# A change to a kernel

A Trainium2 kernel in Tile for eight cores. Each change is traced through the code before it is run; then its result is given, and at the end why.

## The inputs

From the reference program:

~~~python
kernel_name = 'mk_xattn_ffn_d1_seqx_r8_006601'
~~~

The reference program's inputs, by name, type and shape, before any split over the cores:

~~~text
x: bfloat16 [16, 128, 256]
ctx_1024: bfloat16 [16, 128, 128]
fside_BxSx2_0: bfloat16 [16, 128, 2]
L0_xattn_Wq: bfloat16 [256, 256]
L0_xattn_Wkv: bfloat16 [128, 512]
L0_xattn_Wout: bfloat16 [256, 256]
L0_xattn_bout: bfloat16 [256]
L0_ffn_gate_w: bfloat16 [32, 256]
L0_ffn_w_gate_up: bfloat16 [32, 256, 352]
L0_ffn_w_down: bfloat16 [32, 176, 256]
L0_ffn_ws_gate_up: bfloat16 [256, 704]
L0_ffn_ws_down: bfloat16 [352, 256]
~~~

## The kernel

This version passes the check below. Parts that the changes do not touch are left out, as marked.

~~~python
import numpy as np
import concourse.bass as bass
from concourse import mybir
F32 = mybir.dt.float32
BF = mybir.dt.bfloat16
I32 = mybir.dt.int32
AL = mybir.AluOpType
AF = mybir.ActivationFunctionType
AX = mybir.AxisListType
EN = mybir.EngineType
GROUPS = [list(range(8))]
P = 128
EPS = 1e-5
MAGIC = 12582912.0
SCALE = float(1 / np.sqrt(8.0))
BOUND = float(75.0 * np.sqrt(8.0))
def input_shard_spec():
    return {}
FLAG_AT = 0.5
def _bf16_bits(a):
    import ml_dtypes
    return np.asarray(a, dtype=np.float32).astype(ml_dtypes.bfloat16)
def _constants():
    t = np.arange(P)
    eye = np.eye(P, dtype=np.float32)
    ustrict = (t[:, None] < t[None, :]).astype(np.float32)
    ones = np.ones((P, P), np.float32)
    hind = (t[:, None] // 8 == np.arange(16)[None, :]).astype(np.float32)
    iota48 = np.broadcast_to(np.repeat(np.arange(48), 4)[None, :], (P, 192))
    idx2 = np.stack([np.broadcast_to((t + 1)[:, None], (P, 8)), np.broadcast_to(128 * np.arange(8)[None, :], (P, 8))], 2)
    iotat = np.broadcast_to((t + 1)[None, :], (P, P))
    m4 = (((t % 32) // 8)[:, None] == np.arange(4)[None, :]).astype(np.float32)
    early = _bf16_bits(np.concatenate([eye, ones, hind, m4], 1))
    late = _bf16_bits(np.concatenate([ustrict, -1000 * eye, iota48, idx2.reshape(P, 16), iotat], 1))
    zrow = (-1e-20 * np.arange(32)).astype(np.float32)
    frq = np.tile([1.0, 0.01], (P, 1))
    ex = np.zeros((2, 16, 2, 2, P), np.float32)
    for b in range(2):
        for d in range(P):
            ex[:, b * 4 + (d % 8) // 2, b, 0, d] = 1.0
            ex[:, 8 + b * 4 + (d % 8) // 2, b, 1, d] = -1.0 if d % 2 == 0 else 1.0
    f32 = np.concatenate([np.broadcast_to(zrow[None, :], (P, 32)), frq, ((t == 47) | (t == 111))[:, None], (t < 16)[:, None]], 1).astype(np.float32)
    corr = np.broadcast_to((128.0 * np.arange(8))[:, None, None], (8, P, 1)).astype(np.float32).copy()
    return early, late, f32, _bf16_bits(ex.reshape(32, 512)), corr
def kernel(tc, ins, outs):
    nc = tc.nc
    x, ctx, fside = ins["x"], ins["ctx_1024"], ins["fside_BxSx2_0"]
    wq, wkv, wout, bout = (ins["L0_xattn_" + n] for n in ("Wq", "Wkv", "Wout", "bout"))
    gate, wgu, wdn = ins["L0_ffn_gate_w"], ins["L0_ffn_w_gate_up"], ins["L0_ffn_w_down"]
    wsgu, wsdn = ins["L0_ffn_ws_gate_up"], ins["L0_ffn_ws_down"]
    out = outs[0]
    ce, cl, cf, cx, cr = _constants()
    ce_d = nc.inline_tensor(ce, name="c_early")
    cl_d = nc.inline_tensor(cl, name="c_late")
    cf_d = nc.inline_tensor(cf, name="c_f32")
    cx_d = nc.inline_tensor(cx, name="c_rope")
    cr_d = nc.inline_tensor(cr, name="c_core")
    V, S, G, T = nc.vector, nc.scalar, nc.gpsimd, nc.tensor
    with (
        tc.sbuf_pool(name="cst", bufs=1) as cp,
        tc.sbuf_pool(name="wrk", bufs=4) as wp,
        tc.psum_pool(name="pmm", bufs=3) as pmm,
        tc.psum_pool(name="pst", bufs=4) as pst,
        tc.psum_pool(name="pfin", bufs=1) as pfin,
    ):
        def mm(shape=(P, 512), dt=F32):
            return pmm.tile(list(shape), dt, tag="mm", name="mmt")
        def st(shape=(P, 512), dt=F32):
            return pst.tile(list(shape), dt, tag="st", name="stt")
        def sb(shape, dt, name):
            return cp.tile(list(shape), dt, name=name)
        def slow_path():
            wqf, wkvf, wof = sb((P, 2, 256), F32, "z_wq"), sb((P, 512), F32, "z_wkv"), sb((P, 2, 256), F32, "z_wo")
            V.tensor_copy(wqf[:], wqt[:])
            V.tensor_copy(wkvf[:], wkvt[:])
            V.tensor_copy(wof[:], woutt[:])
            wsf, wsdf = sb((P, 2, 704), F32, "z_ws"), sb((88, 4, 256), F32, "z_wsd")
            V.tensor_copy(wsf[:], wsgut[:])
            V.tensor_copy(wsdf[:], wsdnt[:])
            bb = sb((P, 256), BF, "z_bout")
            nc.sync.dma_start(out=bb[:], in_=bout[:].unsqueeze(0).broadcast_to([P, 256]))
            gf, gTf = sb((32, 256), F32, "z_g"), sb((P, 2, 32), F32, "z_gT")
            V.tensor_copy(gf[:], gt[:])
            pg = mm((P, 2, 32))
            for c in range(2):
                T.transpose(pg[:, c, :], gf[:, c * P:(c + 1) * P], idf[0:32, 0:32])
# ... lines 87 to 97 left out
            kM = sb((P, 2, 4, P), F32, "z_kM")
            vf, at = sb((P, 256), F32, "z_v"), sb((P, 256), F32, "z_at")
            mx, sm_, rc = sb((P, 4), F32, "z_mx"), sb((P, 32), F32, "z_sum"), sb((P, 32), F32, "z_rc")
            wq_, wT = sb((P, P), F32, "z_we"), sb((P, P), F32, "z_wT")
# ... lines 102 to 104 left out
            sg, sT = sb((P, 352), F32, "z_sg"), sb((88, 4, P), F32, "z_sT")
            def norm_rows(src, dst):
                V.bn_stats(s6[:], src)
                V.bn_aggr(mv[:], s6[:])
                V.tensor_scalar(ve[:], mv[:, 1:2], EPS, None, AL.add)
                G.tensor_tensor(rs[:], ve[:], epsn[:], AL.pow)
                V.tensor_scalar(dst, src, mv[:, 0:1], rs[:], AL.subtract, AL.mult)
            def transpose2(dst, src):
                p = mm((P, 2, P))
                for c in range(2):
                    T.transpose(p[:, c, :], src[:, c * P:(c + 1) * P], idf[:])
                V.tensor_copy(dst, p[:])
            with tc.For_i(0, 16, 1) as i:
# ... lines 118 to 152 left out
                po = pfin.tile([P, 512], F32, tag="fin", name="z_o")
# ... lines 154 to 167 left out
                V.reciprocal(rc[:], sm_[:])
                V.tensor_tensor(at[:].rearrange("p (h d) -> p h d", d=8), po[:, 0:256].rearrange("p (h d) -> p h d", d=8), rc[:].unsqueeze(2).broadcast_to([P, 32, 8]), AL.mult)
                transpose2(xnT[:], at[:])
                pa = mm((P, 256))
                for c in range(2):
                    T.matmul(pa[:], lhsT=xnT[:, c, :], rhs=wof[:, c, :], start=c == 0, stop=c == 1)
                V.tensor_tensor(x2[:], pa[:], xb[:], AL.add)
                V.tensor_tensor(x2[:], x2[:], bb[:], AL.add)
                norm_rows(x2[:], xn[:])
# ... lines 177 to 220 left out
            io = io48[:, :, 0].unsqueeze(1).broadcast_to([P, 16, 48])
            with tc.For_i(0, 32, 1) as e:
                nc.sync.dma_start(out=wge[:], in_=wgu[bass.ds(e, 1)].rearrange("o (c p) f -> p (o c) f", p=P))
                nc.sync.dma_start(out=wde[:], in_=wdn[bass.ds(e, 1)].rearrange("o (c p) f -> p (o c) f", p=88))
                V.tensor_copy(pe_[:], pos_[:, :, bass.ds(e, 1)].rearrange("p b o -> p (b o)"))
                V.tensor_copy(we_[:], wa[:, :, bass.ds(e, 1)].rearrange("p b o -> p (b o)"))
                V.tensor_tensor(Dz[:], io, pe_[:].unsqueeze(2).broadcast_to([P, 16, 48]), AL.is_equal)
                for c in range(2):
                    pg = mm((P, 48))
                    for b in range(16):
                        T.matmul(pg[:], lhsT=xa[:, b, c * P:(c + 1) * P], rhs=Dz[:, b, :], start=b == 0, stop=b == 15)
                    V.tensor_copy(xgz[:, c, :], pg[:])
                ph = st((88, 4, 48))
                for f in range(4):
                    for c in range(2):
                        T.matmul(ph[:, f, :], lhsT=wge[:, c, f * 88:(f + 1) * 88], rhs=xgz[:, c, :], start=c == 0, stop=c == 1)
                S.activation(sgz[:], ph[:, 0:2, :], AF.Silu)
                V.tensor_tensor(acz[:], sgz[:], ph[:, 2:4, :], AL.mult)
                py = st((48, 256))
                for c in range(2):
                    T.matmul(py[:], lhsT=acz[:, c, :], rhs=wde[:, c, :], start=c == 0, stop=c == 1)
                V.tensor_copy(yz[:], py[:])
                for b in range(16):
                    pt = mm((48, P), BF)
                    T.transpose(pt[:], Dz[:, b, :], idb)
                    V.tensor_copy(DzT[:], pt[:])
                    pa = st((P, 256))
                    T.matmul(pa[:], lhsT=DzT[:], rhs=yz[:], start=True, stop=True)
                    V.scalar_tensor_tensor(acc[:, b, :], pa[:], we_[:, b:b + 1], acc[:, b, :], AL.mult, AL.add)
            V.tensor_copy(xa[:], acc[:])
            nc.sync.dma_start(out=out.rearrange("e s d -> s e d"), in_=xa[:])
        with tc.manual_schedule(engines={EN.PE, EN.Activation, EN.DVE, EN.Pool, EN.SP}):
            pid = nc.sync.partition_id()
            xt, ct, pos = sb((P, 2, 256), BF, "xt"), sb((P, 2, P), BF, "ct"), sb((P, 2, 2), BF, "pos")
            xv = x.rearrange("(two e) s d -> s two e d", two=2)
            cv = ctx.rearrange("(two e) s d -> s two e d", two=2)
            def own(dst, src, b):
                nc.sync.dma_start(out=dst[:, b, :], in_=src[:, b, bass.ds(pid, 1), :].rearrange("s e d -> s (e d)"))
            nc.sync.dma_start(out=pos[:], in_=fside.rearrange("(two e) s d -> s two e d", two=2)[:, :, bass.ds(pid, 1), :].rearrange("s two e d -> s two (e d)"))
            own(xt, xv, 0)
            own(ct, cv, 0)
            ceT = sb((P, 276), BF, "ceT")
            S.dma_start(out=ceT[:], in_=ce_d[:, :])
            cft = sb((P, 36), F32, "cft")
            S.dma_start(out=cft[:], in_=cf_d[:, :])
            wqt = sb((P, 2, 256), BF, "wqt")
            S.dma_start(out=wqt[:], in_=wq.rearrange("(c p) n -> p c n", p=P))
            wkvt = sb((P, 512), BF, "wkvt")
            S.dma_start(out=wkvt[:], in_=wkv[:, :])
            cxt = sb((32, 2, 2, P), BF, "cxt")
            nc.sync.dma_start(out=cxt[:].rearrange("r b c d -> r (b c d)"), in_=cx_d[:, :])
            gt = sb((32, 256), BF, "gt")
            nc.sync.dma_start(out=gt[:], in_=gate[:, :])
            woutt = sb((P, 2, 256), BF, "woutt")
            nc.sync.dma_start(out=woutt[:], in_=wout.rearrange("(c p) n -> p c n", p=P))
            br = sb((1, 256), BF, "br")
            nc.sync.dma_start(out=br[:], in_=bout[:].unsqueeze(0))
            own(xt, xv, 1)
            own(ct, cv, 1)
            NL = cl.shape[1]
            clt = sb((P, NL), BF, "clt")
            nc.sync.dma_start(out=clt[:], in_=cl_d[:, :])
            rcol = sb((P, 1), F32, "rcol")
            nc.sync.dma_start(out=rcol[:], in_=cr_d[bass.ds(pid, 1)].rearrange("e p o -> p (e o)"))
            wsgut = sb((P, 2, 704), BF, "wsgut")
            nc.sync.dma_start(out=wsgut[:], in_=wsgu.rearrange("(c p) f -> p c f", p=P))
            wsdnt = sb((88, 4, 256), BF, "wsdnt")
            nc.sync.dma_start(out=wsdnt[:], in_=wsdn.rearrange("(c p) f -> p c f", p=88))
            wgut = sb((P, 4, 2, 352), BF, "wgut")
            nc.sync.dma_start(out=wgut[:], in_=wgu[bass.ds(pid * 4, 4)].rearrange("e (c p) f -> p e c f", p=P))
            wdnt = sb((88, 4, 2, 256), BF, "wdnt")
            nc.sync.dma_start(out=wdnt[:], in_=wdn[bass.ds(pid * 4, 4)].rearrange("e (c p) f -> p e c f", p=88))
            idb, onesb, hind, m4 = ceT[:, 0:128], ceT[:, 128:256], ceT[:, 256:272], ceT[:, 272:276]
            zt, frq, flm = cft[:, 0:32], cft[:, 32:34], cft[:, 34:36]
            ust, nI = clt[:, 0:128], clt[:, 128:256]
            io48 = clt[:, 256:448].rearrange("p (s e) -> p s e", e=4)
            ix2 = clt[:, 448:464].rearrange("p (b k) -> p b k", k=2)
            iot = clt[:, 464:592]
            warm = sb((P, 512), BF, "warm")
            V.memset(warm[:], 0.0)
            epsn = sb((P, 1), F32, "epsn")
            G.memset(epsn[:], -0.5)
            tka = sb((P, 8, 3), F32, "tka")
            G.memset(tka[:], 0.0)
            tks = sb((P, 3), F32, "tks")
            G.memset(tks[:], 0.0)
            vaug = sb((P, 2, 32, 9), BF, "vaug")
            G.memset(vaug[:], 1.0)
            yall = sb((P, 2, 8, 256), BF, "yall")
            V.memset(yall[:], 0.0)
            dm = sb((1, 1), F32, "dm")
            S.activation(dm[:], warm[0:1, 0:1], AF.Sin)
            ft = [pfin.tile([P, 512], F32, tag="fin", name="warmps"), True]
            def fill(n, w=128, to=None):
                t, flag = (to, True) if to is not None else ft
                for _ in range(n):
                    T.matmul(t[:, 512 - w:512], lhsT=warm[:, 0:128], rhs=warm[:, 0:w], start=flag, stop=flag)
            fill(8, 512)
            wqsw, wksw = sb((P, 2, 256), BF, "wqsw"), sb((P, 256), BF, "wksw")
            def pairswap(ap):
                return ap.rearrange("p (a two) -> p a two", two=2)[:, :, ::-1]
            def pairs(ap):
                return ap.rearrange("p (a two) -> p a two", two=2)
            m4f = sb((P, 4, P), BF, "m4f")
            G.tensor_copy(m4f[:], m4.unsqueeze(2).broadcast_to([P, 4, P]))
            G.tensor_copy(pairs(wqsw[:].rearrange("p c d -> p (c d)")), pairswap(wqt[:].rearrange("p c d -> p (c d)")))
            G.tensor_copy(pairs(wksw[:]), pairswap(wkvt[:, 0:256]))
            idf = sb((P, P), F32, "idf")
            G.tensor_copy(idf[:], idb)
            arg = sb((P, 2, 2, 2, 2), F32, "arg")
            argf = arg[:].rearrange("p c b a f -> p (c b a f)")
            rn, cs = sb((P, 16), F32, "rn"), sb((P, 16), F32, "cs")
            nch = sb((34, 512), BF, "nch")
            km, kml, kmx, qs, qls = [None] * 2, [None] * 2, [None] * 2, [None] * 2, [None] * 2
            wi = sb((P, 8, 6), BF, "wi")
            xT, ctT, mv1, rs1, ctab = [None] * 2, [None] * 2, [None] * 2, [None] * 2, [None] * 2
            pks, pqs, x2ps, x2s, rs2 = [None] * 2, [None] * 2, [None] * 2, [None] * 2, [None] * 2
            x2n = [sb((P, 256), BF, f"x2n{b}") for b in range(2)]
            wt_ = [sb((P, 32, P), BF, f"wt{b}") for b in range(2)]
            def stats1(src, name):
                s6 = sb((P, 6), F32, name + "s")
                V.bn_stats(s6[:], src)
                mv = sb((P, 2), F32, name + "m")
                V.bn_aggr(mv[:], s6[:])
                ve = sb((P, 1), F32, name + "v")
                V.tensor_scalar(ve[:], mv[:, 1:2], EPS, None, AL.add)
                rs = sb((P, 1), F32, name + "r")
                G.tensor_tensor(rs[:], ve[:], epsn[:], AL.pow)
                return mv, rs
            def transposed(src, n, name, pool):
                pt = pool((P, n, P), BF)
                for c in range(n):
                    T.transpose(pt[:, c, :], src[:, c * P:(c + 1) * P], idb)
                r = sb((P, n, P), BF, name)
                S.activation(r[:], pt[:], AF.Copy)
                return r
            def rowsT(w, n, name, pool):
                p1 = pool((n, P), BF)
                T.transpose(p1[:], w[:], idb)
                t1 = sb((n, P), BF, name)
                S.activation(t1[:], p1[:], AF.Copy)
                return t1
            def kproj(b, pk):
                for h in range(2):
                    for c, w in enumerate((wkvt, wksw)):
                        T.matmul(pk[:, (h * 2 + c) * P:(h * 2 + c + 1) * P], lhsT=w[:, h * P:(h + 1) * P], rhs=ctT[b][:, 0, :], start=True, stop=True)
                pks[b] = pk
            def vproj(b, pool):
                pv = pool((P, 256))
                T.matmul(pv[:], lhsT=ctT[b][:, 0, :], rhs=wkvt[:, 256:512], start=True, stop=True)
                S.activation(vaug[:, b, :, 0:8], pv[:].rearrange("p (h d) -> p h d", d=8), AF.Copy)
            def qproj_x(b, pool):
                pq = pool()
                for h in range(2):
                    for s, w in enumerate((wqt, wqsw)):
                        for c in range(2):
                            T.matmul(pq[:, (h * 2 + s) * P:(h * 2 + s + 1) * P], lhsT=w[:, c, h * P:(h + 1) * P], rhs=xT[b][:, c, :], start=(h + s + c) == 0, stop=False)
                pqs[b] = pq
            def qproj_m(b, t1):
                for h in range(2):
                    for s in range(2):
                        T.matmul(pqs[b][:, (h * 2 + s) * P:(h * 2 + s + 1) * P], lhsT=nch[32:34, s * 256 + h * P:s * 256 + (h + 1) * P], rhs=t1[32:34, :], start=False, stop=h + s == 2)
            def table(t1, b, pool, name):
                p2 = pool((P, 2, P))
                for c in range(2):
                    T.matmul(p2[:, c, :], lhsT=cxt[:, b, c, :], rhs=t1[0:32, :], start=True, stop=True)
                r = sb((P, 2, P), F32, name)
                S.activation(r[:], p2[:], AF.Copy)
                return r
            def qsplit(b):
                w = sb((P, 34), BF, f"qw{b}")
                V.tensor_copy(w[:, 32:33], mv1[b][:, 0:1])
                V.tensor_tensor(w[:, 33:34], mv1[b][:, 0:1], w[:, 32:33], AL.subtract)
                V.tensor_scalar(w[:, 0:16], cs[:], rs1[b][:], None, AL.mult)
                V.scalar_tensor_tensor(w[:, 16:32], cs[:], rs1[b][:], w[:, 0:16], AL.mult, AL.subtract)
                return w
            def rope_mul(ps, tab, h):
                tt = wp.tile([P, 2, P], F32, tag="ropet", name="ropet")
                V.tensor_tensor(tt[:], ps[:, h * 256:(h + 1) * 256].rearrange("p (c t) -> p c t", c=2), tab[:], AL.mult)
                return tt
            def rope_add(tt, h, dst, E=V):
                E.tensor_tensor(dst[:, h, :], tt[:, 0], tt[:, 1], AL.add)
            def low_part(E, tt, hi, lo, f32, h):
                E.tensor_tensor(f32[:, h, :], tt[:, 0], tt[:, 1], AL.add)
                E.tensor_tensor(lo[:, h, :], f32[:, h, :], hi[:, h, :], AL.subtract)
            def mask_heads(E, dst, src, h):
                E.tensor_tensor(dst[:, h], src[:, h, :].unsqueeze(1).broadcast_to([P, 4, P]), m4f[:], AL.mult)
            kx, qx = sb((P, 4), F32, "kx"), sb((P, 4), F32, "qx")
            def absmax(dst, b, src):
                V.tensor_reduce(dst[:, b * 2:b * 2 + 2], src[:], AX.X, AL.max, apply_absolute_value=True)
            def terms(b):
                return [(km[b], qs[b])] + ([(km[b], qls[b]), (kml[b], qs[b])] if b == 0 else [])
            def score(b, h, tile, i, n, j):
                kk, qq = terms(b)[n]
                T.matmul(tile[:, j * P:(j + 1) * P], lhsT=kk[32 * i:32 * i + 32, h, j, :], rhs=qq[32 * i:32 * i + 32, h, :], start=n == 0 and j == 0, stop=n == len(terms(b)) - 1 and j == 3, tile_position=(32 * i, 0))
            def scores_par(b, h):
                sts = [st() for _ in range(4)]
                for n in range(len(terms(b))):
                    for j in range(4):
                        for i in range(4):
                            score(b, h, sts[i], i, n, j)
                return sts
            def scores_pair(b, h, i0):
                sts = [st() for _ in range(2)]
                for n in range(len(terms(b))):
                    for j in range(4):
                        for i in range(2):
                            score(b, h, sts[i], i0 + i, n, j)
                return sts
            def exp1(b, h, i, tile):
                hh = h * 16 + i * 4
                S.activation(wt_[b][:, hh:hh + 4, :].rearrange("p h t -> p (h t)"), tile[:], AF.Exp, scale=SCALE)
            ops_, ats, recs, atTs = [None] * 2, [None] * 2, [None] * 2, [None] * 2
            def pv_mm(b, h, rng):
                for i in rng:
                    for j in range(4):
                        hd = h * 16 + i * 4 + j
                        T.matmul(ops_[b][h][:, hd % 16, :], lhsT=wt_[b][:, hd, :], rhs=vaug[:, b, hd, :], start=True, stop=True)
            def norm(b, h):
                hs = slice(h * 16, h * 16 + 16)
                V.reciprocal(recs[b][:, hs], ops_[b][h][:, :, 8])
                V.tensor_tensor(ats[b][:, hs, :], ops_[b][h][:, :, 0:8], recs[b][:, hs].unsqueeze(2).broadcast_to([P, 16, 8]), AL.mult)
            def att_alloc(b, p1):
                dt = F32 if b == 0 else BF
                ops_[b] = [mm((P, 16, 9)), p1((P, 16, 9))]
                ats[b], recs[b], atTs[b] = sb((P, 32, 8), dt, f"at{b}"), sb((P, 32), F32, f"rec{b}"), sb((P, 2, P), BF, f"atT{b}")
            def at_T(b, h, pool=None):
                pt = (pool or mm)((P, P), F32 if b == 0 else BF)
                T.transpose(pt[:], ats[b][:, h * 16:h * 16 + 16, :].rearrange("p h d -> p (h d)"), idf[:] if b == 0 else idb)
                return pt
            def x2_base(b, pa, first):
                T.matmul(pa, lhsT=idb, rhs=xt[:, b, :], start=first, stop=False)
                T.matmul(pa, lhsT=onesb[0:1, :], rhs=br[:], start=False, stop=False)
                x2ps[b] = pa
            def x2_att(b, h):
                T.matmul(x2ps[b], lhsT=atTs[b][:, h, :], rhs=woutt[:, h, :], start=False, stop=h == 1)
            sac = [sb((88, 4, P), BF, f"sac{b}") for b in range(2)]
            def shared_up(xTn, half, tile):
                for n, off in enumerate((0, 352)):
                    for f in range(2):
                        for c in range(2):
                            o = off + (half * 2 + f) * 88
                            T.matmul(tile[0:88, (n * 2 + f) * P:(n * 2 + f + 1) * P], lhsT=wsgut[:, c, o:o + 88], rhs=xTn[:, c, :], start=c == 0, stop=c == 1)
            def shared_silu(b, half, tile):
                sg = sb((88, 256), F32, f"ssg{b}{half}")
                S.activation(sg[:], tile[0:88, 0:256], AF.Silu)
                return sg
            def shared_mul(b, half, tile, sg):
                V.tensor_tensor(sac[b][:, half * 2:half * 2 + 2, :].rearrange("p f t -> p (f t)"), sg[:], tile[0:88, 256:512], AL.mult)
            def shared_down(b, fin, first):
                for f in range(4):
                    T.matmul(fin, lhsT=sac[b][:, f, :], rhs=wsdnt[:, f, :], start=(f == 0 and first), stop=f == 3)
            V.tensor_tensor(arg[:, 1], pos[:].unsqueeze(3).broadcast_to([P, 2, 2, 2]), frq.unsqueeze(1).unsqueeze(1).broadcast_to([P, 2, 2, 2]), AL.mult)
            V.tensor_scalar(arg[:, 0], arg[:, 1], float(np.pi / 2), None, AL.add)
# ... lines 475 to 521 left out
            tq0 = rope_mul(pqs[0], qtab0, 0)
            rope_add(tk1, 1, kh0)
            rope_add(tq0, 0, qh0)
            low_part(V, tq0, qh0, ql0, q32, 0)
            vproj(0, mm)
            fill(2, 256)
            low_part(G, tk1, kh0, kl0, k32, 1)
            mask_heads(G, kml[0], kl0, 1)
            s0 = scores_par(0, 0)
            tq1 = rope_mul(pqs[0], qtab0, 1)
            mask_heads(V, km[0], kh0, 1)
            rope_add(tq1, 1, qh0)
            low_part(V, tq1, qh0, ql0, q32, 1)
            for i in range(4):
                exp1(0, 0, i, s0[i])
            pgc = mm((P, 2, 32))
            kproj(1, mm())
            for c in range(2):
                T.matmul(pgc[:, c, :], lhsT=idb, rhs=gtT[:, c, :], start=c == 0, stop=False)
                for d in range(2):
                    T.matmul(pgc[:, c, :], lhsT=onesb, rhs=gtm[:, d, :], start=False, stop=c + d == 2)
            pw = mm((P, 2, 2, P), BF)
            for a in range(2):
                for c in range(2):
                    T.transpose(pw[:, c, a, :], woutt[:, a, c * P:(c + 1) * P], idb)
            fill(3, 256)
            s1 = scores_pair(0, 1, 0)
            pbt = mm((P, 2, 2), BF)
            for c in range(2):
                T.transpose(pbt[:, c, 0:1], br[:, c * P:(c + 1) * P], idb[0:1, 0:1])
            fb = pfin.tile([P, 512], F32, tag="fin", name="lgx2")
            lg, pa0 = fb[:, 0:32], fb[:, 128:384]
            ft[0], ft[1] = fb, False
            x2_base(0, pa0, True)
            exp1(0, 1, 0, s1[0])
            exp1(0, 1, 1, s1[1])
            gcT, gch, gcl = sb((P, 2, 32), F32, "gcT"), sb((P, 2, 32), BF, "gch"), sb((P, 2, 32), BF, "gcl")
            V.tensor_copy(gcT[:], pgc[:])
            V.tensor_copy(gch[:], pgc[:])
            G.tensor_tensor(gcl[:], gcT[:], gch[:], AL.subtract)
            woT = sb((P, 2, 2, P), BF, "woT")
            V.tensor_copy(woT[:], pw[:])
            bTb, bT = sb((P, 2, P), BF, "bTb"), sb((P, 2), BF, "bT")
            mv1[1], rs1[1] = stats1(xt[:, 1, :], "ln11")
            kh1, qh1 = sb((P, 2, P), BF, "kh1"), sb((P, 2, P), BF, "qh1")
            km[1] = sb((P, 2, 4, P), BF, "km1")
            kmx[1], qs[1] = kh1, qh1
            tk0 = rope_mul(pks[1], ktab1, 0)
            tk1 = rope_mul(pks[1], ktab1, 1)
            s1 += scores_pair(0, 1, 2)
            exp1(0, 1, 2, s1[2])
            exp1(0, 1, 3, s1[3])
            V.tensor_copy(bT[:], pbt[:, :, 0])
            V.tensor_copy(bTb[:], bT[:].unsqueeze(2).broadcast_to([P, 2, P]))
            qw1 = qsplit(1)
            rope_add(tk0, 0, kh1, G)
            rope_add(tk1, 1, kh1, G)
            for h in range(2):
                mask_heads(G, km[1], kh1, h)
            G.tensor_copy(wi[:, :, 0:2], ix2)
            att_alloc(0, st)
            for i, g in enumerate((gch, gcl)):
                for j, w in enumerate((xT[0], bTb)):
                    for c in range(2):
                        T.matmul(lg, lhsT=w[:, c, :], rhs=g[:, c, :], start=False, stop=False)
            pv_mm(0, 0, range(4))
            norm(0, 0)
            wgh, wgl = sb((P, 2, 32), BF, "wgh"), sb((P, 2, 32), BF, "wgl")
            pw2 = st((P, 2, 32))
            for a in range(2):
                for i, g in enumerate((gch, gcl)):
                    for c in range(2):
                        T.matmul(pw2[:, a, :], lhsT=woT[:, c, a, :], rhs=g[:, c, :], start=(i + c + a) == 0, stop=(i + c + a) == 3)
            V.tensor_copy(wgh[:], pw2[:])
            V.tensor_tensor(wgl[:], pw2[:], wgh[:], AL.subtract)
            fill(2, 128)
            pv_mm(0, 1, range(1))
            fill(2, 128)
            pv_mm(0, 1, range(1, 2))
            fill(3, 128)
            sel = sb((P, 32), F32, "sel")
            V.tensor_copy(sel[:], zt)
            x2all = sb((P, 2, 8, P), BF, "x2all")
            iotm = sb((P, P, 8), BF, "iotm")
            mall, wall = sb((P, 8, 4), BF, "mall"), sb((P, 8, 4), BF, "wall")
            oall = [sb((P, 8, 256), BF, f"oall{b}") for b in range(2)]
            with tc.collective(replica_groups=GROUPS, shared_outs=[x2all[:], mall[:], wall[:], tka[:], yall[:], oall[0][:], oall[1][:]], sems=11) as cc:
                sx0, sx1, sm, sw, stk, sy0, sy1, so1a, so1b, so0a, so0b = cc.sems
                atL = sb((P, 2, P), BF, "atL")
                pv_mm(0, 1, range(2, 3))
                pts = [at_T(0, 0, st)]
                fill(3, 128)
                pv_mm(0, 1, range(3, 4))
                norm(0, 1)
                p1 = mm((34, P), BF)
                T.transpose(p1[:], qw1[:], idb)
                fill(4, 128)
                fill(3, 128)
                pts.append(at_T(0, 1, st))
                qt1 = sb((34, P), BF, "qtT1")
                S.activation(qt1[:], p1[:], AF.Copy)
                for h in range(2):
                    S.activation(atTs[0][:, h, :], pts[h][:], AF.Copy)
                    V.tensor_tensor(atL[:, h, :], pts[h][:], atTs[0][:, h, :], AL.subtract)
                pq1 = mm()
                qtab1 = table(qt1, 1, mm, "qtab1")
                for h in range(2):
                    for a, w in ((atTs[0], wgh), (atTs[0], wgl), (atL, wgh)):
                        T.matmul(lg, lhsT=a[:, h, :], rhs=w[:, h, :], start=False, stop=False)
                for h in range(2):
                    x2_att(0, h)
                qproj_x(1, lambda: pq1)
                qproj_m(1, qt1)
                vproj(1, mm)
                tq0 = rope_mul(pqs[1], qtab1, 0)
                rope_add(tq0, 0, qh1, G)
                s2 = scores_par(1, 0)
                gmx, g8, t8 = sb((P, 8), F32, "gmx"), sb((P, 8), F32, "g8"), sb((P, 8), F32, "t8")
                k8, mk = sb((P, 8), I32, "k8"), sb((P, 32), BF, "mk")
                lgv = lg.rearrange("p (g e) -> p g e", e=4)
                V.tensor_reduce(gmx[:], lgv, AX.X, AL.max)
                s6 = sb((P, 6), F32, "ln20s")
                V.bn_stats(s6[:], pa0)
                V.max(g8[:], gmx[:])
                mv2, ve2, rs2[0] = sb((P, 2), F32, "ln20m"), sb((P, 1), F32, "ln20v"), sb((P, 1), F32, "ln20r")
                V.bn_aggr(mv2[:], s6[:])
                V.tensor_scalar(k8[:], gmx[:], g8[:, 2:3], None, AL.is_ge)
                V.tensor_scalar(ve2[:], mv2[:, 1:2], EPS, None, AL.add)
                V.copy_predicated(sel[:].rearrange("p (g e) -> p g e", e=4), k8[:].unsqueeze(2).broadcast_to([P, 8, 4]), lgv)
                G.tensor_tensor(rs2[0][:], ve2[:], epsn[:], AL.pow)
                V.max(t8[:], sel[:])
                V.tensor_scalar(mk[:], sel[:], t8[:, 5:6], None, AL.is_ge)
                cc.remote_dma_broadcast_einops(mall[:], mk[:], remote_sem=sm, rearrange="R p (S f) -> S p R f")
                x2s[0] = sb((P, 256), F32, "x2_0")
                for c in range(2):
                    V.tensor_scalar(x2n[0][:, c * P:(c + 1) * P], pa0[:, c * P:(c + 1) * P], mv2[:, 0:1], rs2[0][:], AL.subtract, AL.mult)
                    cc.remote_dma_broadcast_einops(x2all[:, c], x2n[0][:, c * P:(c + 1) * P], remote_sem=(sx0, sx1)[c], repeat="R p f -> S p R f")
                tq1 = rope_mul(pqs[1], qtab1, 1)
                rope_add(tq1, 1, qh1, G)
                nb, es, er = sb((P, 1), F32, "nb"), sb((P, 1), F32, "es"), sb((P, 1), F32, "er")
                ew, wg = sb((P, 32), F32, "ew"), sb((P, 32), BF, "wg")
                V.tensor_scalar(nb[:], t8[:, 0:1], rs2[0][:], -1.0, AL.mult, AL.mult)
                exp1(1, 0, 0, s2[0])
                exp1(1, 0, 1, s2[1])
                S.activation(x2s[0][:], pa0, AF.Copy)
                S.activation(ew[:], sel[:], AF.Exp, bias=nb[:], scale=rs2[0][:], accum_out=es[:])
                cc.wait_inc(sm, 16, acquire=[mall[:]])
                pp_ = mm()
                fill(7, 256, pp_)
                pp = pp_[:, 0:32].rearrange("p (b e) -> p b e", e=4)
                T.matmul(pp, lhsT=ust, rhs=mall[:], start=True, stop=False)
                T.matmul(pp, lhsT=nI, rhs=mall[:], start=False, stop=False)
                for b in range(7):
                    T.matmul(pp[:, b + 1:8, :], lhsT=onesb, rhs=mall[:, b, :].unsqueeze(1).broadcast_to([P, 7 - b, 4]), start=False, stop=b == 6)
                s3 = scores_pair(1, 1, 0)
                exp1(1, 0, 2, s2[2])
                exp1(1, 0, 3, s2[3])
                x2nT0 = transposed(x2n[0], 2, "x2nT0", mm)
                for i in range(2):
                    exp1(1, 1, i, s3[i])
                fin0 = pfin.tile([P, 512], F32, tag="fin", name="fin0")
                psm = sb((P, 8, 4), BF, "psm")
                V.tensor_scalar(psm[:], pp, 1000.0, None, AL.add)
                D = sb((P, 8, 48, 4), BF, "D")
                for b in range(0, 8, 2):
                    V.tensor_tensor(D[:, b:b + 2], io48.unsqueeze(1).broadcast_to([P, 2, 48, 4]), psm[:, b:b + 2].unsqueeze(2).broadcast_to([P, 2, 48, 4]), AL.is_equal)
                    if b == 6:
                        V.reciprocal(er[:], es[:])
                        V.tensor_scalar(wg[:], ew[:], er[:], 8.0, AL.mult, AL.mult)
                        cc.remote_dma_broadcast_einops(wall[:], wg[:], remote_sem=sw, rearrange="R p (S f) -> S p R f")
                cc.wait_inc(sx0, 16, acquire=[x2all[:, 0]])
                cc.wait_inc(sx1, 16, acquire=[x2all[:, 1]])
                cc.wait_inc(sw, 16, acquire=[wall[:]])
                G.tensor_copy(wi[:, :, 2:6], wall[:])
                G.tensor_copy(iotm[:], iot.unsqueeze(2).broadcast_to([P, P, 8]))
                pgx = [mm(), mm()]
                xg = sb((P, 2, 192), BF, "xg")
                def gather(c):
                    for b in range(8):
                        T.matmul(pgx[c][:, 0:192], lhsT=x2all[:, c, b, :], rhs=D[:, b].rearrange("p s e -> p (s e)"), start=b == 0, stop=b == 7)
                gather(0)
                gather(1)
# ... lines 704 to 718 left out
                def slot_rows(rng):
                    for b in rng:
                        T.matmul(pwi[0:6, 0:192], lhsT=wi[:, b, :], rhs=D[:, b].rearrange("p s e -> p (s e)"), start=b == 0, stop=b == 7)
# ... lines 722 to 730 left out
                                T.matmul(pe[:, sd, f, :], lhsT=wgut[:, e, c, f * 88:(f + 1) * 88], rhs=xs[:, c, :, e], start=c == 0, stop=c == 1)
                    pes.append(pe)
                    sg = sb((88, 2, 2, 48), F32, f"esg{pr}")
                    S.activation(sg[:], pe[:, :, 0:2, :], AF.Tanh, scale=0.5)
                    if pr == 0:
                        exp1(1, 1, 3, s3[3])
                    sgs.append(sg)
                slot_rows(range(4, 8))
                wis = sb((6, 48, 4), BF, "wis")
                S.activation(wis[:].rearrange("p s e -> p (s e)"), pwi[0:6, 0:192], AF.Copy)
                ptk = st()
                def expert_act(pr):
                    V.scalar_tensor_tensor(sgs[pr][:], sgs[pr][:], 1.0, pes[pr][:, :, 0:2, :], AL.add, AL.mult)
                    V.tensor_tensor(ac[:, pr], sgs[pr][:], pes[pr][:, :, 2:4, :], AL.mult)
                def expert_down(pr):
                    py = st()
                    for sd in range(2):
                        for kc in range(2):
                            T.matmul(py[64 * sd:64 * sd + 48, 0:256], lhsT=ac[:, pr, sd, kc, :], rhs=wdnt[:, pr * 2 + sd, kc, :], start=kc == 0, stop=kc == 1, tile_position=(0, 64 * sd))
                    pys.append(py)
                def expert_out(pr):
                    V.tensor_scalar(yt[0:48, pr, :], pys[pr][0:48, 0:256], wsl[0:48, pr:pr + 1], None, AL.mult)
                    S.activation(yt[64:112, pr, :], pys[pr][64:112, 0:256], AF.Copy, scale=wsl[64:112, pr:pr + 1])
                    for o0 in (0, 64):
                        cc.remote_dma_broadcast_einops(yall[o0:o0 + 48, pr], yt[o0:o0 + 48, pr], remote_sem=(sy0, sy1)[pr], repeat="R p f -> S p R f")
                expert_act(0)
                expert_down(0)
                for pr in range(2):
                    for sd in range(2):
                        T.matmul(ptk[64 * sd:64 * sd + 48, pr * 6:pr * 6 + 6], lhsT=wis[:, :, pr * 2 + sd], rhs=idb[0:6, 0:6], start=True, stop=True, tile_position=(0, 64 * sd))
                T.matmul(ptk[0:16, 16:20], lhsT=hind, rhs=kq[:], start=True, stop=True)
                ptk3 = ptk[:, 0:12].rearrange("p (q k) -> p q k", k=6)
                expert_act(1)
                for sd in range(2):
                    V.tensor_copy(wsl[64 * sd:64 * sd + 48, :], ptk[64 * sd:64 * sd + 48, 2 + sd:18 + sd].rearrange("p (q k) -> p q k", k=8)[:, :, 0])
                expert_down(1)
                for o0 in (0, 64):
                    V.tensor_reduce(tks[o0:o0 + 48, 0:2], ptk3[o0:o0 + 48, :, 0:2], AX.X, AL.add)
                V.tensor_reduce(kqm[:], ptk[0:16, 16:20], AX.X, AL.max)
                V.tensor_scalar(tks[0:16, 2:3], kqm[:], BOUND, None, AL.is_le)
                for o0 in (0, 64):
                    cc.remote_dma_broadcast_einops(tka[o0:o0 + 48], tks[o0:o0 + 48], remote_sem=stk, repeat="R p f -> S p R f")
                for h in range(2):
                    pv_mm(1, h, range(4))
                expert_out(0)
                expert_out(1)
                up0 = [st(), st()]
                shared_up(x2nT0, 0, up0[0])
                shared_up(x2nT0, 1, up0[1])
                for h in range(2):
                    norm(1, h)
                    pt = at_T(1, h)
                    S.activation(atTs[1][:, h, :], pt[:], AF.Copy)
                S.activation(dm[:], warm[0:1, 0:1], AF.Silu)
                sg0 = [shared_silu(0, half, up0[half]) for half in range(2)]
                cc.wait_inc(stk, 32, acquire=[tka[:]])
                cc.wait_inc(sy0, 32, acquire=[yall[:, 0]])
                cc.wait_inc(sy1, 32, acquire=[yall[:, 1]])
                rel = sb((P, 2, 8), BF, "rel")
                DT = sb((P, 2, P, 8), BF, "DT")
                def dt(pr, g):
                    V.tensor_tensor(DT[:, pr, g * 64:g * 64 + 64, :], iotm[:, g * 64:g * 64 + 64, :], rel[:, pr, :].unsqueeze(1).broadcast_to([P, 64, 8]), AL.is_equal)
                def combine(pr):
                    for r in range(8):
                        T.matmul(fin0[:, 0:256], lhsT=DT[:, pr, :, r], rhs=yall[:, pr, r, :], start=(pr + r == 0), stop=False)
                V.tensor_scalar(rel[:], tka[:, :, 0:2].rearrange("p r a -> p a r"), rcol[:], None, AL.subtract)
                for pr in range(2):
                    for g in range(2):
                        dt(pr, g)
                pa1 = mm((P, 256))
                x2_base(1, pa1[:], True)
                x2_att(1, 0)
                x2_att(1, 1)
                mv3, rs2[1] = stats1(pa1[:], "ln21")
                V.tensor_scalar(x2n[1][:], pa1[:], mv3[:, 0:1], rs2[1][:], AL.subtract, AL.mult)
                shared_mul(0, 0, up0[0], sg0[0])
                shared_mul(0, 1, up0[1], sg0[1])
                x2s[1] = sb((P, 256), F32, "x2_1")
                S.activation(x2s[1][:], pa1[:], AF.Copy)
                ft[0], ft[1] = mm(), True
                fill(4, 256)
                combine(0)
                combine(1)
                x2nT1 = transposed(x2n[1], 2, "x2nT1", mm)
                shared_down(0, fin0[:, 0:256], False)
                of0 = sb((P, 256), BF, "of0")
                V.tensor_tensor(of0[:], fin0[:, 0:256], x2s[0][:], AL.add)
                for p0, sem in ((0, so0a), (64, so0b)):
                    cc.remote_dma_broadcast_einops(oall[0][p0:p0 + 64], of0[p0:p0 + 64], remote_sem=sem, repeat="R p f -> S p R f")
                fl = sb((P, 8, 3), BF, "fl")
                V.tensor_scalar(fl[:, :, 0:2], tka[:, :, 0:2], 0.0, flm[:, 0:1], AL.is_equal, AL.mult)
                V.tensor_scalar(fl[:, :, 2], tka[:, :, 2], 1.0, flm[:, 1:2], AL.is_lt, AL.mult)
                up1 = [st(), st()]
                shared_up(x2nT1, 0, up1[0])
                shared_up(x2nT1, 1, up1[1])
                pfl = mm((1, 24))
                T.matmul(pfl[:], lhsT=onesb[:, 0:1], rhs=fl[:], start=True, stop=True)
                th1 = [shared_silu(1, half, up1[half]) for half in range(2)]
                for half in range(2):
                    shared_mul(1, half, up1[half], th1[half])
                fin1 = mm((P, 256))
                shared_down(1, fin1[:], True)
                of1 = sb((P, 256), BF, "of1")
                V.tensor_tensor(of1[:], fin1[:], x2s[1][:], AL.add)
                for p0, sem in ((0, so1a), (64, so1b)):
                    cc.remote_dma_broadcast_einops(oall[1][p0:p0 + 64], of1[p0:p0 + 64], remote_sem=sem, repeat="R p f -> S p R f")
                flf, fli = sb((1, 1), F32, "flf"), sb((1, 1), I32, "fli")
                V.tensor_reduce(flf[:], pfl[:], AX.X, AL.max)
                V.tensor_scalar(fli[:], flf[:], FLAG_AT, None, AL.is_ge)
                cc.wait_inc(so0a, 16, acquire=[oall[0][0:64]])
                cc.wait_inc(so0b, 16, acquire=[oall[0][64:128]])
                cc.wait_inc(so1a, 16, acquire=[oall[1][0:64]])
                cc.wait_inc(so1b, 16, acquire=[oall[1][64:128]])
            ov = out.rearrange("(two e) s d -> s two e d", two=2)
            for p0 in (0, 64):
                nc.sync.dma_start(out=ov[p0:p0 + 64, 0], in_=oall[0][p0:p0 + 64])
            for p0 in (0, 64):
                nc.sync.dma_start(out=ov[p0:p0 + 64, 1], in_=oall[1][p0:p0 + 64])
            flag = nc.values_load(fli[0:1, 0:1], min_val=0, max_val=1)
        with tc.If(flag > 0):
            slow_path()
~~~

## The check

Each version is built for the chip and then run in the instruction-level simulator with its race detector on. The run must end, and the outputs must be finite and agree with the reference within bounds. A version can fail by a data race, a semaphore race, a deadlock, NaN or inf, wrong values, a read of memory that it has not written, or a refusal by the build. The simulator fills memory that was never written with NaN and refuses most reads of bytes that still belong to an earlier tile. Tile gives a tile its slot at its first write; tiles of one tag take their slots in the order in which the code first writes them, while other ready work may be reordered; a deadlock over slots is found when the kernel is built. The race detector takes semaphore waits and drains, with what follows from them, as order. Queue order serves between TensorE's matmuls and transposes, except in the row-tile case below; on another engine it does not order a compute instruction's write after an earlier compute instruction's read, whatever the distance. It also counts as data races, when nothing orders them, two engines on one PSUM bank and 32-partition quadrant, reads included; two matmuls from different row tiles of one tiling mode into one bank and quadrant; and two Pool instructions in which different Q7 cores both read or both write the same 16 partitions, the cores being counted from each operand's start partition. A wait on an engine's compute instruction covers its earlier compute instructions. Most reads of SBUF or PSUM bytes last written under another tensor's name are refused, padding included.

## Change 1, to the kernel above

~~~diff
--- before.py
+++ after.py
@@ -1,3 +1,4 @@
+from concourse.libnrt import PhysicalAddress, get_dma_mask_from_physical, logical_to_physical_core_id
 import numpy as np
 import concourse.bass as bass
 from concourse import mybir
@@ -605,8 +606,8 @@
             iotm = sb((P, P, 8), BF, "iotm")
             mall, wall = sb((P, 8, 4), BF, "mall"), sb((P, 8, 4), BF, "wall")
             oall = [sb((P, 8, 256), BF, f"oall{b}") for b in range(2)]
-            with tc.collective(replica_groups=GROUPS, shared_outs=[x2all[:], mall[:], wall[:], tka[:], yall[:], oall[0][:], oall[1][:]], sems=11) as cc:
-                sx0, sx1, sm, sw, stk, sy0, sy1, so1a, so1b, so0a, so0b = cc.sems
+            with tc.collective(replica_groups=GROUPS, shared_outs=[x2all[:], mall[:], wall[:], tka[:], yall[:], oall[0][:], oall[1][:]], sems=9) as cc:
+                sx0, sx1, sm, sw, stk, sy0, sy1, so0, so1 = cc.sems
                 atL = sb((P, 2, P), BF, "atL")
                 pv_mm(0, 1, range(2, 3))
                 pts = [at_T(0, 0, st)]
@@ -813,10 +814,18 @@
                 combine(1)
                 x2nT1 = transposed(x2n[1], 2, "x2nT1", mm)
                 shared_down(0, fin0[:, 0:256], False)
+                def to_first(b, src, sem):
+                    for arm in tc.SwitchCoreId([EN.Pool]):
+                        r = arm.logical % 8
+                        first = logical_to_physical_core_id(arm.logical - r, arm.node_id_4)
+                        at = PhysicalAddress.from_phys(first, node_id=arm.node_id_4)
+                        mask = get_dma_mask_from_physical(arm.pa.phys, at.phys)
+                        cc.remote_dma(oall[b][:, r], src[:], remote_sem=sem, pid=at.pnc, routing_id=at.rid, dma_engine_mask=mask)
+                        if r == 0:
+                            cc.wait_inc(sem, 96, acquire=[oall[b][:]])
                 of0 = sb((P, 256), BF, "of0")
                 V.tensor_tensor(of0[:], fin0[:, 0:256], x2s[0][:], AL.add)
-                for p0, sem in ((0, so0a), (64, so0b)):
-                    cc.remote_dma_broadcast_einops(oall[0][p0:p0 + 64], of0[p0:p0 + 64], remote_sem=sem, repeat="R p f -> S p R f")
+                to_first(0, of0, so0)
                 fl = sb((P, 8, 3), BF, "fl")
                 V.tensor_scalar(fl[:, :, 0:2], tka[:, :, 0:2], 0.0, flm[:, 0:1], AL.is_equal, AL.mult)
                 V.tensor_scalar(fl[:, :, 2], tka[:, :, 2], 1.0, flm[:, 1:2], AL.is_lt, AL.mult)
@@ -832,15 +841,10 @@
                 shared_down(1, fin1[:], True)
                 of1 = sb((P, 256), BF, "of1")
                 V.tensor_tensor(of1[:], fin1[:], x2s[1][:], AL.add)
-                for p0, sem in ((0, so1a), (64, so1b)):
-                    cc.remote_dma_broadcast_einops(oall[1][p0:p0 + 64], of1[p0:p0 + 64], remote_sem=sem, repeat="R p f -> S p R f")
+                to_first(1, of1, so1)
                 flf, fli = sb((1, 1), F32, "flf"), sb((1, 1), I32, "fli")
                 V.tensor_reduce(flf[:], pfl[:], AX.X, AL.max)
                 V.tensor_scalar(fli[:], flf[:], FLAG_AT, None, AL.is_ge)
-                cc.wait_inc(so0a, 16, acquire=[oall[0][0:64]])
-                cc.wait_inc(so0b, 16, acquire=[oall[0][64:128]])
-                cc.wait_inc(so1a, 16, acquire=[oall[1][0:64]])
-                cc.wait_inc(so1b, 16, acquire=[oall[1][64:128]])
             ov = out.rearrange("(two e) s d -> s two e d", two=2)
             for p0 in (0, 64):
                 nc.sync.dma_start(out=ov[p0:p0 + 64, 0], in_=oall[0][p0:p0 + 64])
~~~

### Trace

1. The hunks in order.
 - An import of `PhysicalAddress`, `get_dma_mask_from_physical` and `logical_to_physical_core_id`.
 - The collective takes `sems=9`. `so0a, so0b, so1a, so1b` become `so0, so1`; the shared outputs stay.
 - A helper `to_first` on Pool, with one arm per core. It sends a [128, 256] BF tile to `oall[b][:, r]` of the group's first core, and core r = 0 alone waits for 96. The call `to_first(0, of0, so0)` replaces two half broadcasts.
 - `to_first(1, of1, so1)` replaces the other two.
 - Four waits of 16 over `oall` are removed.
 - The output DMAs after the collective are untouched. No PSUM bank or pool tag changes.

2. Names and counts. The new unpack lists `sx0, sx1, sm, sw, stk, sy0, sy1, so0, so1`, which is nine names for `sems=9`. No printed line still uses `so0a`, `so0b`, `so1a` or `so1b`: the four waits and both broadcast loops went together. This closes.

3. Shapes. `oall[b]` is (P, 8, 256) BF, so `oall[b][:, r]` is [128, 256], 512 bytes per partition. `of0` and `of1` are (P, 256) BF. Source and destination agree for r = 0, 3 and 7. Eight senders fill indices 0 to 7 on the first core, with disjoint destinations. Both ends are SBUF, legal for DMA.

4. Semaphore arithmetic. Is 96 the full total? In the old code one broadcast from each of eight senders is met at 16, so each sender gives 2 per destination. `stk` has two broadcasts per sender and waits for 32, which agrees. This fits sixteen engines shared among eight destinations, each posting +1; the Trainium skill's page "DMA: Bandwidth & Descriptors" says each participating engine's last descriptor is an ordered +1. The new `remote_dma` carries `dma_engine_mask=mask`, so its contribution can follow the size of the mask. A total of 96 over eight senders is 12 on average, for instance four senders with 16 engines and four with 8. If each gave 16, the total would be 128, and 96 would be met by six senders. The mask helper's body is not printed, and the Trainium skill does not say how many engines it selects. The number is consistent with routes of two widths and cannot be refuted here.

5. Deadlock. On core 0, Pool issues its own send before waiting on `so0`. Core 5 sends in its arm and does not wait. Do the other cores need something from core 0 after that wait? Their `of0` depends on `tka` and `yall`. Core 0 sent those in `expert_out` and in the `tks` broadcast, earlier in its Pool stream. Their `of1` depends only on local work after the same exchanges. Core 0 meets `so1` later in the same way. No cycle appears.

6. Source lifetime. `of0` and `of1` live in `cst` with bufs=1 and have no later writer. A send still reading them meets no overwrite. The two waits use different semaphores, so half 0 cannot fill the count of half 1.

7. The first core's readers. After the collective, `nc.sync.dma_start(out=ov[p0:p0 + 64, 0], in_=oall[0][p0:p0 + 64])` reads all eight rank rows. Core 0 acquired `oall[b][:]` in its arm, so the data have landed there if 96 is the full count. Tile has the Pool access to order SP behind.

8. The other cores. Who writes `oall` on core 1? Before the change every sender broadcast with `repeat="R p f -> S p R f"`, so each core received eight rows. Now the destination is always `at.pnc`, derived from `arm.logical - r`, which for core 1 is core 0. Core 1's own `oall[0][:, 1]` is not written either, since its send lands in core 0's SBUF. No memset of `oall` is among the printed lines, and an omitted one could supply only placeholder values, not the result. Cores 4 and 7 fare the same.

9. The read on those cores. The four output DMAs sit outside `to_first`, outside any `SwitchCoreId` and after the collective, so all eight cores run them. On core 1, `in_=oall[0][0:64]` reads 8 × 256 BF elements per partition that nothing has written. The old broadcasts closed exactly this, together with the removed waits. The memory holds the simulator's NaN filling, and that would go to core 1's `out`. `slow_path` would rewrite `out` only when `flag > 0`; for ordinary inputs the flag is expected to be 0, so it does not rescue those cores.

10. Could this be harmless? Only if neither the reads nor the outputs of cores 1 to 7 count. The check requires finite outputs and names a read of unwritten memory as a failure. The form of the change suggests only the first core's output was meant to matter, which leaves a real chance of a pass.

11. Weighing. Names, shapes, deadlock order and source lifetime close. The count of 96 stays plausible but unproved. The unwritten `oall` on seven cores is met on every schedule, at the first output DMA after the collective. The forecast is a read of never-written memory, with NaN in those cores' outputs as the nearby alternative symptom.

Verdict before the run: it reads memory that it has not written, or goes out of bounds (chance of passing: 42 in 100).

### Result

The version read memory that it had not written, or went out of bounds.

~~~text
concourse.bass_interp.WorkerFailure: Worker process crashed during simulation: 2 (exit code 1), 3 (exit code 1), 4 (exit code 1), 5 (exit code 1), 6 (exit code 1), 7 (exit code 1)
Worker 2 raised RuntimeError: Attempt to read data for sbuf tensor oall0_570 (id: 102) accessed memory that's uninitialized
(The other workers' errors are in this exception's `raised`, and on stderr.)
~~~

## Trying a fix

Step 9 found it: `oall0_570` is `oall[0]`, read unwritten by the output DMAs. Six workers, 2 to 7, crashed; only worker 2's text is printed, and core 7 is not listed. The `oall[1]` loop has the same slip. Only the first core's arm may store.

~~~diff
--- before.py
+++ after.py
@@ -847,8 +847,9 @@
                 V.tensor_scalar(fli[:], flf[:], FLAG_AT, None, AL.is_ge)
             ov = out.rearrange("(two e) s d -> s two e d", two=2)
-            for p0 in (0, 64):
-                nc.sync.dma_start(out=ov[p0:p0 + 64, 0], in_=oall[0][p0:p0 + 64])
-            for p0 in (0, 64):
-                nc.sync.dma_start(out=ov[p0:p0 + 64, 1], in_=oall[1][p0:p0 + 64])
+            for arm in tc.SwitchCoreId([EN.SP]):
+                if arm.logical % 8 == 0:
+                    for b in range(2):
+                        for p0 in (0, 64):
+                            nc.sync.dma_start(out=ov[p0:p0 + 64, b], in_=oall[b][p0:p0 + 64])
             flag = nc.values_load(fli[0:1, 0:1], min_val=0, max_val=1)
         with tc.If(flag > 0):
~~~

Only core 0 then reads `oall`, where all eight rank rows arrive, and its SP reads wait for 96 on `so0` and `so1`. Cores 1 to 7 no longer touch the buffer. Their `out` stays unwritten on the fast path, which fails if the check compares every core's output. The count of 96, hidden so far by the crash, may also be wrong. Both risks are substantial, so the odds are about even. Chance of passing: 52 in 100.

The patched version passed the check.

The run confirms that with the store kept to the first core's arm no unwritten byte is read, that 96 is accepted, and that the check does not need the other cores' fast-path `out`; the patched version was not run on a chip. The patch cures the fault and gives up the stores of those seven cores, four DMAs on each. "Only the first core's arm may store" is too strong: another core could store once its own `oall` is written.

## Why change 1 failed

A buffer that peers fill holds data only on the cores that the sends name, and a read outside any arm runs on every core. This follows from `at.pnc` in `to_first` and from the output DMAs after the collective. Before the change, `repeat="R p f -> S p R f"` filled the rows on every core, and the waits of 16 ordered the output DMAs behind that. A wait declared on the other cores could not have created the data.

On a chip the failing version would store stale SBUF bytes in the outputs of cores 1 to 7, with core 0 fed as before. Whether that harms depends on whether anyone uses those outputs.

The trace in hindsight. The forecast was right. Steps 8 and 9 decided it. The results settle step 10's doubt: such a read is refused even though the patched version passes without those cores' fast-path outputs.

Step 5 is false in "before waiting on `so0`": `cc.wait_inc` without `block_collective=True` executes nothing, so Pool does not stop there; later accesses to `oall` wait. Its finding of no cycle stands. Step 7 errs in the same way in "Tile has the Pool access to order SP behind": no Pool instruction waits there, and on core 0 the output DMAs, as later reads of the acquired `oall`, themselves wait for the count.

Step 4 left 96 unproved and offered four senders of 16 engines and four of 8 as an example. The patched version keeps 96 and `sems=9`, so the check accepts the count; the split by sender is not printed. Step 9 named NaN in `out` as what follows, but the checker refused the read first. Its example is core 1, which is worker 2; the message lists only workers 2 to 7, so it does not show core 7 failing, and the reason for that is not printed.

To carry over. When a broadcast to all cores becomes a send to one core, list what every other core still reads from the destination buffer, and either find a write of those bytes on that core, its own or a peer's, that the read waits for, or keep the read to the core that receives them.
